# A change to a kernel

A Trainium2 kernel in Tile. Each change is traced through the code before it is run; then its result is given, and at the end why.

## The inputs

The reference program's inputs, by name, type and shape:

~~~text
x: float32 [8, 512, 2048]
ctx_4096: float32 [8, 512, 2048]
mask_Bx1x4096_ff1: float32 [8, 1, 2048]
g_xattn: float32 [1]
g_ffn: float32 [1]
L0_xattn_Wq: float32 [256, 512]
L0_xattn_bq: float32 [256]
L0_xattn_Wk: float32 [256, 512]
L0_xattn_bk: float32 [256]
L0_xattn_Wv: float32 [256, 512]
L0_xattn_bv: float32 [256]
L0_xattn_Wo: float32 [512, 256]
L0_xattn_bo: float32 [512]
L0_ffn_router_weight: float32 [64, 2048]
L0_ffn_router_bias: float32 [64]
L0_ffn_expert_bias: float32 [64, 2048]
~~~

## The kernel

This version passes the check below.

~~~python
import math
from contextlib import ExitStack
import concourse.bass as bass
import concourse.tile as tile
from concourse import mybir
from concourse.masks import make_identity
from concourse._compat import with_exitstack
F32 = mybir.dt.float32
BF16 = mybir.dt.bfloat16
AF = mybir.ActivationFunctionType
ALU = mybir.AluOpType
AX = mybir.AxisListType
PSUM = bass.MemoryType.PSUM
P = 128
EPS = 1e-5
NEG = -1e9
def bf16_terms(value, n):
    import ml_dtypes
    terms = []
    for _ in range(n):
        t = float(ml_dtypes.bfloat16(value))
        terms.append(t)
        value -= t
    assert value == 0.0
    return terms
@with_exitstack
def flamingo_gated_kernel(
    ctx: ExitStack,
    tc: tile.TileContext,
    x: bass.AP,
    c: bass.AP,
    masks: bass.AP,
    g_xattn: bass.AP,
    g_ffn: bass.AP,
    wqT: bass.AP,
    bq: bass.AP,
    wkT: bass.AP,
    bk: bass.AP,
    wvT: bass.AP,
    bv: bass.AP,
    woT: bass.AP,
    bo: bass.AP,
    rwT: bass.AP,
    rb: bass.AP,
    eb: bass.AP,
    out: bass.AP,
):
    nc = tc.nc
    B, D, S = x.shape
    DK = wqT.shape[1]
    E = eb.shape[0]
    H = 8
    DH = DK // H
    W = P
    NM = D // P
    NE = DK // P
    HR = P // DH
    CW = 512
    NCH = S // CW
    NPP = 2
    HW = NPP * W
    NH = CW // HW
    NK = S // P
    KC = CW // P
    NC = B * NCH
    NG = NC * NH
    SPB = NCH * NH
    SW = 512
    scale = 1.0 / math.sqrt(DH)
    const = ctx.enter_context(tc.tile_pool(name="const", bufs=1))
    work = ctx.enter_context(tc.tile_pool(name="work", bufs=2))
    small = ctx.enter_context(tc.tile_pool(name="small", bufs=2))
    ps_sc = ctx.enter_context(tc.tile_pool(name="ps_sc", bufs=1, space=PSUM))
    ps_tr = ctx.enter_context(tc.tile_pool(name="ps_tr", bufs=2, space=PSUM))
    ps_mm = ctx.enter_context(tc.tile_pool(name="ps_mm", bufs=2, space=PSUM))
    ctx.enter_context(tc.manual_schedule())
    def columns(ch):
        return slice((ch % NCH) * CW, (ch % NCH + 1) * CW)
    def rows_of(t, b, cs):
        return t[b, :, cs].rearrange("(m p) s -> p m s", p=P)
    raw, xn, cxs, mks, xr = {}, {}, {}, {}, {}
    def load_raw(b, i):
        m, j = i // (S // SW), i % (S // SW)
        t = work.tile([P, SW], F32, tag="raw", name=f"raw_{b}_{i}")
        nc.sync.dma_start(t, x[b, m * P : (m + 1) * P, j * SW : (j + 1) * SW])
        raw[b, i] = t
    def load_xn(ch):
        t = work.tile([P, NM, CW], F32, tag="xn", name=f"xn_{ch}")
        nc.sync.dma_start(t, rows_of(x, ch // NCH, columns(ch)))
        xn[ch] = t
    def load_cx(ch, h, queue=nc.sync, tag="cx"):
        t = work.tile([P, NM, HW], F32, tag=tag, name=f"cx_{ch}_{h}")
        s0 = (ch % NCH) * CW + h * HW
        queue.dma_start(t, rows_of(c, ch // NCH, slice(s0, s0 + HW)))
        cxs[ch, h] = t
    def load_mask(ch):
        t = work.tile([P, CW], F32, tag="mk", name=f"mk_{ch}", bufs=4)
        nc.sync.dma_start(t, masks[ch // NCH, :, columns(ch)].to_broadcast([P, CW]))
        mks[ch] = t
    def load_xr(ch, queue=nc.sync):
        t = work.tile([P, NM, CW], F32, tag="xr", name=f"xr_{ch}", bufs=6)
        queue.dma_start(t, rows_of(x, ch // NCH, columns(ch)))
        xr[ch] = t
    wv_sb = const.tile([P, NM, DK], F32, name="wv_sb")
    wq_sb = const.tile([P, NM, DK], F32, name="wq_sb")
    wk_sb = const.tile([P, NM, DK], F32, name="wk_sb")
    wo_sb = const.tile([P, NE, D], F32, name="wo_sb")
    rw_sb = const.tile([P, NK, E], F32, name="rw_sb")
    eb_sb = const.tile([2 * E, S], F32, name="eb_sb")
    bv_sb = const.tile([P, DK], F32, name="bv_sb")
    rb_sb = const.tile([P, E], F32, name="rb_sb")
    bq_sb = const.tile([P, NE], F32, name="bq_sb")
    bk_sb = const.tile([P, NE], F32, name="bk_sb")
    bo_sb = const.tile([P, NM], F32, name="bo_sb")
    gates = const.tile([P, 2], F32, name="gates")
    for j in range(NCH):
        xr[j] = work.tile([P, NM, CW], F32, tag="xr", name=f"xr_{j}", bufs=6)
    def load_first_x(m):
        for j in range(NCH):
            queue_ = nc.scalar if j >= NCH // 2 and m < NM - 1 else nc.sync
            queue_.dma_start(xr[j][:, m, :], x[0, m * P : (m + 1) * P, columns(j)])
    nc.sync.dma_start(wv_sb, wvT.rearrange("(m p) e -> p m e", p=P))
    load_cx(0, 0, nc.scalar)
    load_first_x(0)
    load_cx(0, 1)
    load_cx(1, 0, tag="o")
    nc.sync.dma_start(wq_sb, wqT.rearrange("(m p) e -> p m e", p=P))
    nc.scalar.dma_start(wk_sb, wkT.rearrange("(m p) e -> p m e", p=P))
    load_first_x(1)
    def load_rest():
        load_first_x(2)
        load_first_x(3)
        load_mask(0)
        nc.sync.dma_start(bv_sb, bv.partition_broadcast(P))
        with nc.allow_non_contiguous_dma(reason="short bias vectors onto partitions"):
            nc.sync.dma_start(bq_sb, bq.rearrange("(t p) -> p t", p=P))
            nc.sync.dma_start(bk_sb, bk.rearrange("(t p) -> p t", p=P))
            nc.sync.dma_start(bo_sb, bo.rearrange("(t p) -> p t", p=P))
        nc.sync.dma_start(gates[:, 0:1], g_xattn.partition_broadcast(P))
        nc.sync.dma_start(gates[:, 1:2], g_ffn.partition_broadcast(P))
        nc.sync.dma_start(rb_sb, rb.partition_broadcast(P))
        load_mask(1)
    def load_later_weights():
        nc.sync.dma_start(wo_sb, woT.rearrange("(t p) d -> p t d", p=P))
        nc.sync.dma_start(rw_sb, rwT.rearrange("(k p) e -> p k e", p=P))
        for i in range(2):
            nc.sync.dma_start(eb_sb[i * E : (i + 1) * E, :], eb)
    ident = const.tile([P, P], F32, name="ident")
    make_identity(nc, ident)
    ident2 = const.tile([P, E], F32, name="ident2")
    for i in range(2):
        nc.vector.tensor_copy(
            ident2[i * E : (i + 1) * E, :], ident[i * E : (i + 1) * E, i * E : (i + 1) * E]
        )
    ones = const.tile([P, P], F32, name="ones")
    nc.vector.memset(ones, 1.0 / S)
    negw = const.tile([P, P], BF16, name="negw")
    nc.vector.memset(negw, 0.0)
    terms = bf16_terms(NEG, 3)
    for r in range(HR):
        for i in reversed(range(3)):
            nc.vector.memset(negw[r * DH : r * DH + i + 1, :], terms[i])
    d1, d2 = slice(0, NM // 2), slice(NM // 2, NM)
    ws = [const.tile([P, NM // 2, DK], F32, name=f"ws{i}") for i in (1, 2, 4)]
    ws1, ws2, ws4 = ws
    w11, w12, w21, w22 = wk_sb[:, d1, :], wk_sb[:, d2, :], wq_sb[:, d1, :], wq_sb[:, d2, :]
    def weight_sums():
        nc.vector.tensor_tensor(ws1, w21, w22, ALU.add)
        nc.vector.tensor_tensor(ws2, ws1, w11, ALU.subtract)
        nc.vector.tensor_tensor(ws4, w12, ws2, ALU.subtract)
    def weight_sums_in_place():
        nc.vector.tensor_tensor(w21, w11, w21, ALU.subtract)
        nc.scalar.activation(w22, w22, AF.Copy, scale=-1.0)
    half = const.tile([P, NM], F32, name="half")
    nc.vector.memset(half, -0.5)
    tgates = const.tile([P, 2], F32, name="tgates")
    rwsum = const.tile([P, E], F32, name="rwsum")
    spare = const.tile([P, 1], F32, name="spare")
    def table_of_exps():
        nc.scalar.activation(spare, half[:, 0:1], AF.Exp)
    st1, ln1, st2, lns, nmrs = {}, {}, {}, {}, {}
    def aggregate(st, n, name, m0=0, m1=NM):
        if name not in lns:
            lns[name] = (
                small.tile([P, NM, 2], F32, tag="mv", name=f"mv{name}", bufs=4),
                small.tile([P, NM], F32, tag="var", name=f"v{name}"),
                small.tile([P, NM], F32, tag="rstd", name=f"rs{name}", bufs=4),
                small.tile([P, NM], F32, tag="newton", name=f"y{name}"),
                small.tile([P, NM], F32, tag="nmean", name=f"nmean{name}", bufs=4),
            )
        mv, v, r, y, nmean = lns[name]
        ms = slice(m0, m1)
        for m in range(m0, m1):
            nc.vector.bn_aggr(mv[:, m, :], st[:, m, :n, :])
        e = nc.gpsimd
        e.tensor_scalar(v[:, ms], mv[:, ms, 1], EPS, None, ALU.add)
        e.tensor_tensor(r[:, ms], v[:, ms], half[:, ms], ALU.pow)
        e.tensor_tensor(y[:, ms], r[:, ms], r[:, ms], ALU.mult)
        e.tensor_tensor(y[:, ms], y[:, ms], v[:, ms], ALU.mult)
        e.tensor_scalar(y[:, ms], y[:, ms], -0.5, 1.5, ALU.mult, ALU.add)
        e.tensor_tensor(r[:, ms], r[:, ms], y[:, ms], ALU.mult)
        e.tensor_scalar(nmean[:, ms], mv[:, ms, 0], -1.0, None, ALU.mult)
        if m1 == NM:
            del lns[name]
        return nmean, r
    def statistics(b, m, piece, x_):
        if b not in st1:
            st1[b] = small.tile([P, NM, S // 512, 6], F32, tag="st1", name=f"st1_{b}")
        nc.vector.bn_stats(st1[b][:, m, piece, :], x_)
    def stats_x(b, i):
        per = S // SW
        m, j = i // per, i % per
        t = raw.pop((b, i))
        for k in range(SW // 512):
            statistics(b, m, j * (SW // 512) + k, t[:, k * 512 : (k + 1) * 512])
    def shares_of_mean(b, ms=slice(0, NM)):
        if b not in nmrs:
            nmrs[b] = small.tile([P, NM], F32, tag="nmr", name=f"nmr_{b}")
        nmean, rs = ln1[b]
        nc.gpsimd.tensor_tensor(nmrs[b][:, ms], nmean[:, ms], rs[:, ms], ALU.mult)
    def norm(ch, ms=range(NM)):
        b = ch // NCH
        source = xr[ch] if ch < NCH else xn[ch]
        if ch not in xn:
            xn[ch] = work.tile([P, NM, CW], F32, tag="xn", name=f"xn_{ch}")
        for m in ms:
            nc.scalar.activation(
                xn[ch][:, m, :], source[:, m, :], AF.Identity,
                bias=nmrs[b][:, m : m + 1], scale=ln1[b][1][:, m : m + 1],
            )
    xts = {}
    c1, c2 = slice(0, CW // 2), slice(CW // 2, CW)
    def sums_of_x(ch, k):
        b11, b12 = xn[ch][:, d1, c1], xn[ch][:, d1, c2]
        b21, b22 = xn[ch][:, d2, c1], xn[ch][:, d2, c2]
        if k == 0:
            xts[ch] = work.tile([P, 3, NM // 2, CW // 2], F32, tag="xt", name=f"xt_{ch}", bufs=1)
        t2, t3, t4 = (xts[ch][:, i, :, :] for i in range(3))
        if k == 0:
            nc.gpsimd.tensor_tensor(t3, b22, b12, ALU.subtract)
        elif k == 1:
            nc.gpsimd.tensor_tensor(t2, t3, b11, ALU.add)
        else:
            nc.gpsimd.tensor_tensor(b12, b12, b11, ALU.subtract)
            nc.gpsimd.tensor_tensor(t4, t2, b21, ALU.subtract)
    qss, kss, vTs, m01s, mnegs = {}, {}, {}, {}, {}
    def mask(ch):
        m01 = work.tile([P, CW], F32, tag="m01", name=f"m01_{ch}", bufs=1)
        nc.vector.tensor_scalar(m01, mks[ch], 0.0, scale, ALU.is_gt, ALU.mult)
        mneg = work.tile([P, CW], BF16, tag="mneg", name=f"mneg_{ch}")
        nc.vector.tensor_scalar(mneg, m01, 0.0, None, ALU.is_equal)
        m01s[ch], mnegs[ch] = m01, mneg
    def new_queries_and_keys(ch):
        qss[ch] = work.tile([P, NE, CW], F32, tag="qs", name=f"qs_{ch}")
        kss[ch] = work.tile([P, NE, CW], F32, tag="ks", name=f"ks_{ch}")
    late = []
    def product(shape, name, r=None):
        if late:
            late.append(late.pop(0))
            r = late[0]
        if r is not None:
            return ps_sc.tile(shape, F32, tag=f"sc{r}", name=name)
        return ps_mm.tile(shape, F32, tag="mm", name=name)
    def first_queries_and_keys():
        parts = [(w, e, product([P, CW], f"pf_{i}_{e}", NE * i + e))
                 for i, w in enumerate((wq_sb, wk_sb)) for e in range(NE)]
        for m in range(NM):
            for i, (w, e, pt) in enumerate(parts):
                nc.tensor.matmul(
                    pt, w[:, m, e * P : (e + 1) * P], xn[0][:, m, :],
                    start=(m == 0), stop=(m == NM - 1),
                )
                if m < NM - 1:
                    continue
                if i < NE:
                    nc.scalar.activation(
                        qss[0][:, e, :], pt, AF.Identity, bias=bq_sb[:, e : e + 1]
                    )
                else:
                    nc.vector.scalar_tensor_tensor(
                        kss[0][:, e, :], pt, bk_sb[:, e : e + 1], m01s[0], ALU.add, ALU.mult
                    )
            yield
    def queries_and_keys(ch, e, between):
        es = slice(e * P, (e + 1) * P)
        x_, t_ = xn[ch], xts[ch]
        q, k = qss[ch][:, e, :], kss[ch][:, e, :]
        bq_, bk_ = bq_sb[:, e : e + 1], bk_sb[:, e : e + 1]
        s1, s5, u2, u4 = (
            work.tile([P, CW // 2], F32, tag=t, name=f"{t}_{ch}_{e}", bufs=1)
            for t in ("s1", "s5", "u2", "u4")
        )
        banks = [product([P, 2, CW // 2], f"qk_{ch}_{e}_0")]
        def block(i, w_, xb):
            out_ = banks[i // 2][:, i % 2, :]
            for j in range(NM // 2):
                nc.tensor.matmul(
                    out_, w_[:, j, es], xb[:, j, :], start=(j == 0), stop=(j == NM // 2 - 1)
                )
            return out_
        p1 = block(0, w11, x_[:, d1, c1])
        p6 = block(1, ws2, t_[:, 0, :, :])
        nc.vector.tensor_copy(s1, p1)
        nc.vector.tensor_tensor(u2, p6, s1, ALU.add)
        banks.append(product([P, 2, CW // 2], f"qk_{ch}_{e}_1"))
        p2 = block(2, w12, x_[:, d2, c1])
        p5 = block(3, ws1, x_[:, d1, c2])
        nc.vector.scalar_tensor_tensor(k[:, c1], p2, bk_, s1, ALU.add, ALU.add)
        nc.vector.tensor_copy(s5, p5)
        nc.gpsimd.tensor_tensor(u4, u2, s5, ALU.add)
        between(0)
        banks.append(product([P, 2, CW // 2], f"qk_{ch}_{e}_2"))
        p7 = block(4, w21, t_[:, 1, :, :])
        p3 = block(5, ws4, x_[:, d2, c2])
        u3 = work.tile([P, CW // 2], F32, tag="s1", name=f"u3_{ch}_{e}", bufs=1)
        nc.vector.scalar_tensor_tensor(u3, p7, bq_, u2, ALU.add, ALU.add)
        nc.gpsimd.tensor_tensor(q[:, c2], u3, s5, ALU.add)
        nc.vector.scalar_tensor_tensor(k[:, c2], p3, bk_, u4, ALU.add, ALU.add)
        between(1)
        banks.append(product([P, 2, CW // 2], f"qk_{ch}_{e}_3"))
        p4 = block(6, w22, t_[:, 2, :, :])
        nc.vector.tensor_tensor(q[:, c1], p4, u3, ALU.add)
        nc.vector.tensor_tensor(k, k, m01s[ch], ALU.mult)
    pvs = {}
    def values(ch, h, i, r=None):
        if (ch, h) not in pvs:
            pvs[ch, h] = product([P, NPP, DK], f"pv_{ch}_{h}", r)
        cx, pv = cxs[ch, h], pvs[ch, h]
        for m in range(NM):
            nc.tensor.matmul(
                pv[:, i, :], cx[:, m, i * W : (i + 1) * W], wv_sb[:, m, :],
                start=(m == 0), stop=(m == NM - 1),
            )
    def values_out(ch, h):
        pv = pvs.pop((ch, h))
        del cxs[ch, h]
        vT = work.tile([P, NPP, DK], F32, tag="vT", name=f"vT_{ch}_{h}", bufs=4)
        nc.vector.tensor_tensor(vT, pv, bv_sb[:, None, :].to_broadcast([P, NPP, DK]), ALU.add)
        vTs[ch, h] = vT
    pairs = {}
    def scores(g):
        ch, h = g // NH, g % NH
        sc = [ps_sc.tile([P, NPP, NE, W], F32, tag=f"sc{r}", name=f"sc_{g}_{r}") for r in range(HR)]
        rows = [slice(r * DH, (r + 1) * DH) for r in range(HR)]
        bias = mnegs[ch][:, h * HW : (h + 1) * HW].rearrange("p (a w) -> p a w", w=W)
        for r in range(HR):
            nc.tensor.matmul(
                sc[r], negw[rows[r], :],
                bias[rows[r], :, None, :].to_broadcast([DH, NPP, NE, W]),
                start=True, stop=False,
            )
        for i in range(NPP):
            ws = slice(h * HW + i * W, h * HW + (i + 1) * W)
            for e in range(NE):
                for r in range(HR):
                    nc.tensor.matmul(
                        sc[r][:, i, e, :], qss[ch][rows[r], e, ws], kss[ch][rows[r], e, ws],
                        start=False, stop=(i == NPP - 1 and e == NE - 1),
                    )
        nmx = small.tile([P, HR, NPP, NE], F32, tag="nmx", name=f"nmx_{g}")
        at = [work.tile([P, H, W], F32, tag="at", name=f"at_{g}_{i}", bufs=4) for i in range(NPP)]
        rsum = small.tile([P, NPP, H], F32, tag="rsum", name=f"rsum_{g}")
        pairs[g] = {"sc": sc, "nmx": nmx, "at": at, "rsum": rsum, "atT": {}}
    def maxima(g, rs):
        p = pairs[g]
        for r in rs:
            nc.vector.tensor_reduce(p["nmx"][:, r, :, :], p["sc"][r], AX.X, ALU.max, negate=True)
    def exps(g, q):
        p = pairs[g]
        i = q // 2
        for r in (2 * (q % 2), 2 * (q % 2) + 1):
            for e in range(NE):
                h = e * HR + r
                nc.scalar.activation(
                    p["at"][i][:, h, :], p["sc"][r][:, i, e, :], AF.Exp,
                    bias=p["nmx"][:, r, i, e : e + 1], accum_out=p["rsum"][:, i, h : h + 1],
                )
    def divide(g, i, engine=None):
        p = pairs[g]
        rs = p["rsum"][:, i, :]
        nc.vector.reciprocal(rs, rs)
        (engine or nc.gpsimd).tensor_tensor(
            p["at"][i], p["at"][i], rs[:, :, None].to_broadcast([P, H, W]), ALU.mult
        )
    os_ = {}
    def turn(g, k):
        p = pairs[g]
        i, e = k // NE, k % NE
        if e == 0:
            p["atT"][i] = work.tile([P, H, W], F32, tag="atT", name=f"atT_{g}_{i}")
        pt = ps_tr.tile([P, HR, W], F32, tag="tr", name=f"pt_{g}_{k}")
        for r in range(HR):
            nc.tensor.transpose(pt[:, r, :], p["at"][i][:, e * HR + r, :], ident)
        p["pt"] = pt
    def turned(g, k):
        p = pairs[g]
        i, e = k // NE, k % NE
        nc.scalar.copy(p["atT"][i][:, e * HR : (e + 1) * HR, :], p.pop("pt"))
    def weigh(g):
        p = pairs[g]
        ch, hf = g // NH, g % NH
        if late:
            pa = product([P, NE, NPP, W], f"pa_{g}")
        else:
            pa = ps_tr.tile([P, NE, NPP, W], F32, tag="tr", name=f"pa_{g}")
        for i in range(NPP):
            for h in range(H):
                e, r = h // HR, h % HR
                nc.tensor.matmul(
                    pa[r * DH : (r + 1) * DH, e, i, :], vTs[ch, hf][:, i, h * DH : (h + 1) * DH],
                    p["atT"][i][:, h, :], start=True, stop=True,
                )
        p["pa"] = pa
    def weighed(g):
        ch, hf = g // NH, g % NH
        if hf == 0:
            os_[ch] = work.tile([P, NE, CW], F32, tag="o", name=f"o_{ch}")
        nc.scalar.copy(
            os_[ch][:, :, hf * HW : (hf + 1) * HW],
            pairs[g]["pa"].rearrange("p e i w -> p e (i w)"),
        )
        del pairs[g], vTs[ch, hf]
    x1T, lgT, pos, pls = {}, {}, {}, {}
    whole = slice(0, CW)
    halves = [slice(i * HW, (i + 1) * HW) for i in range(NH)]
    def gelu(ch, cs=whole):
        o = os_[ch][:, :, cs]
        nc.scalar.activation(o, o, AF.Gelu)
    def attend(ch, m, cs=whole, r=None, engine=None, tag=("x1T", 4)):
        po = product([P, CW], f"po_{ch}_{m}_{cs.start}", r)
        for e in range(NE):
            nc.tensor.matmul(
                po[:, cs], wo_sb[:, e, m * P : (m + 1) * P], os_[ch][:, e, cs],
                start=(e == 0), stop=(e == NE - 1),
            )
        xc = xr[ch][:, m, cs]
        t = work.tile([P, CW], F32, tag=tag[0], name=f"t_{ch}_{m}_{cs.start}", bufs=tag[1])
        nc.vector.scalar_tensor_tensor(
            t[:, cs], po[:, cs], bo_sb[:, m : m + 1], mks[ch][:, cs], ALU.add, ALU.mult
        )
        (engine or nc.gpsimd).tensor_tensor(xc, t[:, cs], xc, ALU.add)
    st2n = {}
    def statistics2(ch, m, cs=whole):
        b = ch // NCH
        if b not in st2:
            st2[b] = small.tile([P, NM, NCH + 1, 6], F32, tag="st2", name=f"st2_{b}")
        n = st2n.get((b, m), 0)
        st2n[b, m] = n + 1
        nc.vector.bn_stats(st2[b][:, m, n, :], xr[ch][:, m, cs])
    def turn_x(ch, k, engine=None):
        px = ps_tr.tile([P, NM, P], F32, tag="tr", name=f"px_{ch}_{k}")
        for m in range(NM):
            nc.tensor.transpose(px[:, m, :], xr[ch][:, m, k * P : (k + 1) * P], ident)
        t = work.tile([P, NM, P], F32, tag="x1T", name=f"x1T_{ch}_{k}", bufs=4)
        if engine is nc.vector:
            nc.vector.tensor_copy(t, px)
        else:
            nc.scalar.copy(t, px)
        x1T[ch, k] = t
    def logits(ch, ms=slice(0, NM)):
        pl = product([P, D], f"pl_{ch}_{ms.start}")
        for k in range(KC):
            rows = slice((k % 2) * E, (k % 2 + 1) * E)
            nc.tensor.matmul(
                pl[rows, ms.start * P : ms.stop * P], rw_sb[:, (ch % NCH) * KC + k, :],
                x1T[ch, k][:, ms, :].rearrange("p m d -> p (m d)"),
                start=(k < 2), stop=(k >= KC - 2),
            )
        if ms.stop == NM:
            for k in range(KC):
                del x1T[ch, k]
        pls[ch] = pl
    def logits_out(ch, ms=slice(0, NM)):
        b = ch // NCH
        ds = slice(ms.start * P, ms.stop * P)
        pl = pls.pop(ch)[:, ds]
        if ch % NCH == 0:
            lgT[b] = work.tile([P, D], F32, tag="lgT", name=f"lgT_{b}", bufs=1)
            nc.vector.tensor_copy(lgT[b], pl)
        else:
            nc.vector.tensor_tensor(lgT[b][:, ds], pl, lgT[b][:, ds], ALU.add)
    experts = {}
    def gather(b, ms=range(NM)):
        t = experts[b]
        if 0 in ms:
            t["pg"] = ps_tr.tile([P, NM, E], F32, tag="tr", name=f"pg_{b}")
            t["lg"] = small.tile([P, NM, E], F32, tag="lg", name=f"lg_{b}", bufs=1)
        for m in ms:
            nc.tensor.matmul(
                t["pg"][:, m, :], lgT[b][:, m * P : (m + 1) * P], ident2, start=True, stop=True
            )
    def gathered(b):
        t = experts[b]
        nc.scalar.copy(t["lg"], t["pg"])
        t["pg"] = t["lg"]
    def choose(b):
        t = experts[b]
        lg, rs = t["lg"], t["rs"]
        for m in range(NM):
            nc.vector.scalar_tensor_tensor(
                lg[:, m, :], t["pg"][:, m, :], rs[:, m : m + 1], rb_sb, ALU.mult, ALU.add
            )
        nm = small.tile([P, NM], F32, tag="nm", name=f"nm_{b}")
        nc.vector.tensor_reduce(nm, lg, AX.X, ALU.max, negate=True)
        es = small.tile([P, NM], F32, tag="es", name=f"es_{b}")
        t.update(es=es, nm=nm)
    def choose_exps(b):
        t = experts[b]
        lg, es, nm = t["lg"], t["es"], t["nm"]
        for m in range(NM):
            nc.scalar.activation(
                lg[:, m, :], lg[:, m, :], AF.Exp, bias=nm[:, m : m + 1],
                accum_out=es[:, m : m + 1],
            )
    def select(b):
        t = experts[b]
        lg, es = t["lg"], t["es"]
        nc.vector.reciprocal(es, es)
        nc.vector.tensor_tensor(lg, lg, es[:, :, None].to_broadcast([P, NM, E]), ALU.mult)
        top = small.tile([P, NM, 8], F32, tag="top", name=f"top_{b}")
        rest = small.tile([P, NM, E], F32, tag="rest", name=f"rest_{b}", bufs=1)
        for m in range(NM):
            nc.vector.max(top[:, m, :], lg[:, m, :])
        a = small.tile([P, NM], F32, tag="xa", name=f"xa_{b}")
        d = small.tile([P, NM], F32, tag="xd", name=f"xd_{b}")
        nc.vector.tensor_reduce(a, top, AX.X, ALU.add)
        for m in range(NM):
            nc.vector.match_replace(rest[:, m, :], top[:, m, :], lg[:, m, :], 0.0)
        nc.vector.tensor_tensor(rest, lg, rest, ALU.subtract)
        nc.gpsimd.tensor_tensor(a, a, t["rs"], ALU.mult)
        nc.gpsimd.tensor_scalar_mul(a, a, tgates[:, 1:2])
        nc.gpsimd.tensor_tensor(d, a, t["nmean"], ALU.mult)
        nc.gpsimd.tensor_scalar(a, a, 1.0, None, ALU.add)
        t.update(a=a, d=d, rest=rest)
    def turn_weights(b):
        t = experts[b]
        rest = t.pop("rest")
        wT = small.tile([P, NM // 2, P], F32, tag="wT", name=f"wT_{b}", bufs=1)
        pw = product([P, NM // 2, P], f"pw_{b}", None if late else 1)
        for mp in range(NM // 2):
            nc.tensor.transpose(
                pw[:, mp, :], rest[:, 2 * mp : 2 * mp + 2, :].rearrange("p m e -> p (m e)"), ident
            )
        nc.scalar.activation(wT, pw, AF.Copy, scale=tgates[:, 1:2])
        t["wT"] = wT
    def scale_x(b, k, rows=range(2), engine=None):
        t = experts[b]
        j, mp = k // 2, k % 2
        for i in rows:
            m = 2 * mp + i
            xc = xr[b * NCH + j][:, m, :]
            a, d = t["a"][:, m : m + 1], t["d"][:, m : m + 1]
            if engine is nc.scalar:
                nc.scalar.activation(xc, xc, AF.Identity, bias=d, scale=a)
            else:
                nc.gpsimd.tensor_scalar(xc, xc, a, d, ALU.mult, ALU.add)
    held = {}
    def mix(b, k, hold=False):
        t = experts[b]
        j, mp = k // 2, k % 2
        js = slice(j * CW, (j + 1) * CW)
        held[b, k] = []
        for i in range(2):
            rows = slice(i * E, (i + 1) * E)
            pt = product([P, CW], f"pb_{b}_{k}_{i}")
            nc.tensor.matmul(pt, t["wT"][rows, mp, :], eb_sb[rows, js], start=True, stop=True)
            held[b, k].append(pt)
        if not hold:
            added(b, k)
    def added(b, k, queues=(nc.sync,)):
        j, mp = k // 2, k % 2
        ch = b * NCH + j
        n = 2 // len(queues)
        for i, pt in enumerate(held.pop((b, k))):
            xc = xr[ch][:, 2 * mp + i, :]
            nc.vector.tensor_tensor(xc, pt, xc, ALU.add)
            if (i + 1) % n == 0:
                ms = slice(2 * mp + i + 1 - n, 2 * mp + i + 1)
                queues[i // n].dma_start(rows_of(out, b, columns(ch))[:, ms, :], xr[ch][:, ms, :])
        if mp == 1:
            del xr[ch]
    def mix_with_x(b, k):
        t = experts[b]
        j, mp = k // 2, k % 2
        pb = [product([P, CW], f"pb_{b}_{k}_{i}") for i in range(2)]
        for i in range(2):
            nc.tensor.matmul(
                pb[i], ident, xr[b * NCH + j][:, 2 * mp + i, :], start=True, stop=False
            )
        for i in range(2):
            rows = slice(i * E, (i + 1) * E)
            nc.tensor.matmul(
                pb[i], t["wT"][rows, mp, :], eb_sb[rows, j * CW : (j + 1) * CW],
                start=False, stop=True,
            )
        held[b, k] = pb
    def mixed_with_x(b, k, i):
        j, m = k // 2, 2 * (k % 2) + i
        ch = b * NCH + j
        nc.scalar.copy(xr[ch][:, m, :], held[b, k][i])
        nc.sync.dma_start(rows_of(out, b, columns(ch))[:, m, :], xr[ch][:, m, :])
    projections = first_queries_and_keys()
    for i in range(NPP):
        values(0, 0, i)
    new_queries_and_keys(0)
    load_rest()
    nc.scalar.activation(spare, half[:, 0:1], AF.Identity)
    for i in range(NPP):
        values(0, 1, i)
    pvs[1, 0] = ps_tr.tile([P, NPP, DK], F32, tag="tr", name="pv_1_0")
    for i in range(NPP):
        values(1, 0, i)
    for m in range(NM):
        for j in range(NCH):
            statistics(0, m, j, xr[j][:, m, :])
        ln1[0] = aggregate(st1[0], S // 512, "1_0", m, m + 1)
        shares_of_mean(0, slice(m, m + 1))
        norm(0, (m,))
        norm(1, (m,))
        if m == NM - 1:
            mask(0)
            weight_sums()
            values_out(0, 0)
            values_out(0, 1)
            values_out(1, 0)
        next(projections)
    st1.pop(0)
    for k in range(3):
        sums_of_x(1, k)
    weight_sums_in_place()
    load_cx(1, 1)
    load_later_weights()
    nc.scalar.activation(tgates, gates, AF.Tanh)
    nc.vector.tensor_scalar_mul(bo_sb, bo_sb, tgates[:, 0:1])
    NPIECE = NM * S // SW
    queue = [(b, i) for b in range(1, B) for i in range(NPIECE)]
    for i in range(2):
        load_raw(*queue.pop(0))
    def router_sums():
        nc.vector.tensor_reduce(rwsum, rw_sb.rearrange("p k e -> p e k"), AX.X, ALU.add)
    def centre_router():
        pr = ps_tr.tile([P, E], F32, tag="tr", name="pr")
        nc.tensor.matmul(pr, ones, rwsum, start=True, stop=True)
        nc.vector.tensor_tensor(
            rw_sb, rw_sb, pr[:, None, :].to_broadcast([P, NK, E]), ALU.subtract
        )
    LAG = 12
    PER = NPIECE // SPB
    last = NC - 1
    pieces_left = [(b, i) for b in range(1, B) for i in range(NPIECE)]
    for g in range(NG - NH):
        ch, h = g // NH, g % NH
        even = h == 0
        nxt = ch + 1
        g1 = g - 1 if g >= 1 else None
        g2 = g - 2 if g >= 2 else None
        n_pieces = [2, 2, 4, 4, 4][g] if g < 5 else PER
        pieces = [pieces_left.pop(0) for _ in range(n_pieces) if pieces_left]
        mb, mk = (g - LAG) // SPB, (g - LAG) % SPB
        steps = [mk] if mb >= 0 else []
        xch = ch - 2 if even and ch >= 2 else None
        lch = ch - 2 if not even and ch >= 2 else None
        pch = ch - 1 if not even and ch >= 1 else None
        vals = [] if (nxt, h) in ((1, 0), (last, NH - 1)) else [(nxt, h)]
        b4 = ch // NCH - 1
        fin = g % SPB if b4 >= 0 else None
        def turn_(k):
            if g1 is not None:
                turn(g1, k)
                turned(g1, k)
        def turn_x_(k):
            if xch is not None:
                turn_x(xch, k)
        if even:
            if nxt > 1:
                load_cx(nxt, 1)
            if nxt < last and nxt + 1 >= NCH:
                load_xn(nxt + 1)
        elif nxt < last:
            load_cx(nxt + 1, 0)
        if even and NCH <= ch - 1:
            load_xr(ch - 1)
        scores(g)
        if g2 is not None:
            weigh(g2)
            weighed(g2)
        maxima(g, (0, 1))
        maxima(g, (2, 3))
        def read_x(n):
            for b, i in pieces[:n]:
                stats_x(b, i)
                if queue:
                    load_raw(*queue.pop(0))
            del pieces[:n]
        exps(g, 0)
        if even:
            if xch is not None:
                for m in (2, 3):
                    attend(xch, m)
                del os_[xch], mks[xch]
            exps(g, 1)
            exps(g, 2)
            if g > 0:
                mask(nxt)
            turn_(0)
            turn_(1)
            exps(g, 3)
            if fin != 4:
                for k in steps:
                    scale_x(mb, k)
            if g > 0:
                divide(g, 0)
            if g == 0:
                load_mask(2)
        else:
            exps(g, 1)
            if lch is not None:
                logits(lch)
                logits_out(lch)
            turn_(0)
            exps(g, 2)
            exps(g, 3)
            for k in steps:
                scale_x(mb, k)
            if g > 1:
                divide(g, 0)
            b1 = g // SPB + 1
            if g % SPB == 5 and b1 < B:
                ln1[b1] = aggregate(st1.pop(b1), S // 512, f"1_{b1}")
                shares_of_mean(b1)
        def between(i):
            if even:
                if g == 0 and i == 0:
                    divide(g, 0)
                    mask(nxt)
                turn_x_(i)
            elif i == 0:
                if g == 1:
                    divide(g, 0)
                turn_(1)
                if fin == 3:
                    gather(b4)
                    gathered(b4)
                if pch is not None:
                    gelu(pch)
            else:
                turn_(2)
                if pch is not None and nxt < last:
                    load_mask(nxt + 1)
        if even:
            new_queries_and_keys(nxt)
        queries_and_keys(nxt, h, between)
        if fin == 3:
            choose(b4)
        divide(g, 1)
        if not even and nxt < last:
            if (nxt + 1) % NCH == 0:
                norm(nxt + 1)
            sums_of_x(nxt + 1, 0)
        if fin == 4:
            select(b4)
        def stats():
            sch = xch if fin != 4 else None
            if fin == 5:
                sch = ch - 2
            if sch is not None:
                for m in range(NM):
                    statistics2(sch, m)
            read_x(PER)
        if fin != 4:
            stats()
        if fin == 2:
            nmean, rs = aggregate(st2.pop(b4), NCH, f"2_{b4}")
            experts[b4] = {"nmean": nmean, "rs": rs}
        if even:
            turn_x_(2)
            for c_, h_ in vals:
                values(c_, h_, 0, 0)
                turn_(2)
                values(c_, h_, 1)
            if not vals:
                turn_(2)
            if nxt < last and (nxt + 1) % NCH:
                norm(nxt + 1, (0, 1))
            for c_, h_ in vals:
                values_out(c_, h_)
            if fin == 4:
                stats()
            if fin == 4:
                turn_weights(b4)
            turn_x_(3)
            turn_(3)
            if nxt < last and (nxt + 1) % NCH:
                norm(nxt + 1, (2, 3))
            if fin == 4:
                for k in steps:
                    scale_x(mb, k)
        else:
            turn_(3)
            if pch is not None:
                table_of_exps()
            if fin == 3:
                choose_exps(b4)
            for c_, h_ in vals:
                values(c_, h_, 0, 0)
                values(c_, h_, 1)
                values_out(c_, h_)
            if pch is not None:
                for m in (0, 1):
                    attend(pch, m, r=m + 1)
            if nxt < last:
                sums_of_x(nxt + 1, 1)
                sums_of_x(nxt + 1, 2)
        if g == 1:
            nc.scalar.activation(wo_sb, wo_sb, AF.Copy, scale=tgates[:, 0:1])
        if g == 2:
            router_sums()
        if g == 3:
            centre_router()
        read_x(len(pieces))
        for k in steps:
            mix(mb, k)
    z, b, h0 = last, B - 1, NG - NH
    g = h0 + 1
    t_raw = ("raw", 2)
    def turn_(g_, *ks):
        for k in ks:
            turn(g_, k)
            turned(g_, k)
    load_xr(z - 1)
    for k in (2, 3):
        scale_x(b - 1, k)
    scores(h0)
    weigh(h0 - 2)
    weighed(h0 - 2)
    maxima(h0, (0, 1))
    maxima(h0, (2, 3))
    exps(h0, 0)
    exps(h0, 1)
    for m in (2, 3):
        attend(z - 2, m, tag=t_raw)
    divide(h0, 0)
    turn_(h0 - 1, 0, 1)
    exps(h0, 2)
    mix(b - 1, 2)
    turn_(h0 - 1, 2)
    exps(h0, 3)
    turn_(h0 - 1, 3)
    turn_x(z - 2, 0, nc.vector)
    turn_x(z - 2, 1, nc.vector)
    divide(h0, 1)
    values(z, 1, 0)
    scores(g)
    weigh(h0 - 1)
    weighed(h0 - 1)
    maxima(g, (0, 1))
    maxima(g, (2, 3))
    turn_(h0, 0)
    exps(g, 0)
    values(z, 1, 1)
    values_out(z, 1)
    turn_(h0, 1)
    exps(g, 1)
    divide(g, 0)
    turn_x(z - 2, 2, nc.vector)
    exps(g, 2)
    mix(b - 1, 3)
    load_xr(z)
    exps(g, 3)
    divide(g, 1)
    turn_(h0, 2)
    turn_x(z - 2, 3, nc.vector)
    turn_(h0, 3)
    gelu(z - 1)
    weigh(h0)
    weighed(h0)
    for k in (4, 5):
        scale_x(b - 1, k)
    logits(z - 2)
    logits_out(z - 2)
    for m in range(NM):
        statistics2(z - 2, m)
    turn_(g, 0, 1)
    late += [0, 1, 2, 3, None, None]
    for m in (0, 1):
        attend(z - 1, m, tag=t_raw)
    turn_(g, 2, 3)
    weigh(g)
    weighed(g)
    gelu(z)
    for m in (2, 3):
        attend(z - 1, m, tag=t_raw)
    for k in (6, 7):
        scale_x(b - 1, k)
    mix(b - 1, 4)
    table_of_exps()
    xz = work.tile([P, KC, NM, P], F32, tag="xn", name="xz")
    for k in range(KC):
        x1T[z, k] = xz[:, k, :, :]
    def turn_last(m):
        px = ps_tr.tile([P, KC, P], F32, tag="tr", name=f"px_{z}_m{m}")
        for k in range(KC):
            nc.tensor.transpose(px[:, k, :], xr[z][:, m, k * P : (k + 1) * P], ident)
        nc.scalar.copy(xz[:, :, m, :], px)
    for m in (0, 1):
        attend(z, m, engine=nc.vector, tag=t_raw)
        statistics2(z - 1, m)
        statistics2(z, m)
        turn_x(z - 1, m)
    mix(b - 1, 5)
    attend(z, 2, engine=nc.vector, tag=t_raw)
    turn_x(z - 1, 2)
    attend(z, 3, engine=nc.vector, tag=t_raw)
    for m in (2, 3):
        statistics2(z - 1, m)
        statistics2(z, m)
    experts[b] = dict(zip(("nmean", "rs"), aggregate(st2.pop(b), NCH, f"2_{b}")))
    turn_x(z - 1, 3)
    turn_last(0)
    turn_last(1)
    logits(z - 1)
    logits_out(z - 1)
    turn_last(2)
    turn_last(3)
    most = slice(0, NM - 1)
    logits(z, most)
    logits_out(z, most)
    logits(z, slice(NM - 1, NM))
    logits_out(z, slice(NM - 1, NM))
    gather(b, range(NM - 1))
    gather(b, (NM - 1,))
    for k in (6, 7):
        mix_with_x(b - 1, k)
    choose(b)
    choose_exps(b)
    mixed_with_x(b - 1, 6, 0)
    mixed_with_x(b - 1, 6, 1)
    mixed_with_x(b - 1, 7, 0)
    select(b)
    turn_weights(b)
    mixed_with_x(b - 1, 7, 1)
    for k in range(2 * NCH):
        scale_x(b, k, (0,), nc.scalar)
        scale_x(b, k, (1,))
    for k in range(2 * NCH):
        mix(b, k, hold=True)
        added(b, k, {0: (nc.sync,) * 2, 2 * NCH - 1: (nc.sync, nc.scalar)}.get(k, (nc.sync,)))
_TRANSPOSED = ["L0_xattn_Wq", "L0_xattn_Wk", "L0_xattn_Wv", "L0_xattn_Wo", "L0_ffn_router_weight"]
_INS = [
    "x", "ctx_4096", "mask_Bx1x4096_ff1", "g_xattn", "g_ffn",
    "L0_xattn_Wq", "L0_xattn_bq", "L0_xattn_Wk", "L0_xattn_bk", "L0_xattn_Wv", "L0_xattn_bv",
    "L0_xattn_Wo", "L0_xattn_bo",
    "L0_ffn_router_weight", "L0_ffn_router_bias", "L0_ffn_expert_bias",
]
_OUT = ((8, 512, 2048), "float32")
def kernel(**inputs):
    import numpy as np
    import concourse.bacc as bacc
    from concourse.bass_utils import run_bass_kernel_spmd
    nc = bacc.Bacc("TRN2", target_bir_lowering=False, num_devices=1)
    arrays, args = {}, []
    for name in _INS:
        a = np.asarray(inputs[name])
        a = np.ascontiguousarray(a.T if name in _TRANSPOSED else a)
        arrays[f"in_{name}"] = a
        args.append(
            nc.dram_tensor(f"in_{name}", a.shape, mybir.dt.from_np(a.dtype), kind="ExternalInput").ap()
        )
    shape, dtype = _OUT
    res = nc.dram_tensor(
        "out_dram", shape, mybir.dt.from_np(np.dtype(dtype)), kind="ExternalOutput"
    ).ap()
    with tile.TileContext(nc) as tc:
        flamingo_gated_kernel(tc, *args, res)
    r = run_bass_kernel_spmd(nc, [arrays], core_ids=[0])
    return r.results[0]["out_dram"]
~~~

## The check

Each version is built for the chip and then run in the instruction-level simulator with its race detector on. The run must end, and the outputs must be finite and agree with the reference within bounds. A version can fail by a data race, a semaphore race, a deadlock, NaN or inf, wrong values, a read of memory that it has not written, or a refusal by the build. The simulator fills memory that was never written with NaN and refuses most reads of bytes that still belong to an earlier tile. Tile gives a tile its slot at its first write; tiles of one tag take their slots in the order in which the code first writes them, while other ready work may be reordered; a deadlock over slots is found when the kernel is built.

## Change 1, to the kernel above

~~~diff
--- before.py
+++ after.py
@@ -480,10 +480,12 @@
         else:
             nc.vector.tensor_tensor(lgT[b][:, ds], pl, lgT[b][:, ds], ALU.add)
     experts = {}
+    def span(ms):
+        return slice(ms[0], ms[-1] + 1)
     def gather(b, ms=range(NM)):
         t = experts[b]
+        t["pg"] = ps_tr.tile([P, NM, E], F32, tag="tr", name=f"pg_{b}_{ms[0]}")
         if 0 in ms:
-            t["pg"] = ps_tr.tile([P, NM, E], F32, tag="tr", name=f"pg_{b}")
             t["lg"] = small.tile([P, NM, E], F32, tag="lg", name=f"lg_{b}", bufs=1)
         for m in ms:
             nc.tensor.matmul(
@@ -493,56 +495,59 @@
         t = experts[b]
         nc.scalar.copy(t["lg"], t["pg"])
         t["pg"] = t["lg"]
-    def choose(b):
+    def choose(b, ms=range(NM)):
         t = experts[b]
-        lg, rs = t["lg"], t["rs"]
-        for m in range(NM):
+        if 0 in ms:
+            t["nm"] = small.tile([P, NM], F32, tag="nm", name=f"nm_{b}")
+            t["es"] = small.tile([P, NM], F32, tag="es", name=f"es_{b}")
+        lg, rs, s = t["lg"], t["rs"], span(ms)
+        for m in ms:
             nc.vector.scalar_tensor_tensor(
                 lg[:, m, :], t["pg"][:, m, :], rs[:, m : m + 1], rb_sb, ALU.mult, ALU.add
             )
-        nm = small.tile([P, NM], F32, tag="nm", name=f"nm_{b}")
-        nc.vector.tensor_reduce(nm, lg, AX.X, ALU.max, negate=True)
-        es = small.tile([P, NM], F32, tag="es", name=f"es_{b}")
-        t.update(es=es, nm=nm)
-    def choose_exps(b):
+        nc.vector.tensor_reduce(t["nm"][:, s], lg[:, s, :], AX.X, ALU.max, negate=True)
+    def choose_exps(b, ms=range(NM)):
         t = experts[b]
         lg, es, nm = t["lg"], t["es"], t["nm"]
-        for m in range(NM):
+        for m in ms:
             nc.scalar.activation(
                 lg[:, m, :], lg[:, m, :], AF.Exp, bias=nm[:, m : m + 1],
                 accum_out=es[:, m : m + 1],
             )
-    def select(b):
+    def select(b, ms=range(NM)):
         t = experts[b]
-        lg, es = t["lg"], t["es"]
-        nc.vector.reciprocal(es, es)
-        nc.vector.tensor_tensor(lg, lg, es[:, :, None].to_broadcast([P, NM, E]), ALU.mult)
-        top = small.tile([P, NM, 8], F32, tag="top", name=f"top_{b}")
-        rest = small.tile([P, NM, E], F32, tag="rest", name=f"rest_{b}", bufs=1)
-        for m in range(NM):
+        if 0 in ms:
+            t["top"] = small.tile([P, NM, 8], F32, tag="top", name=f"top_{b}")
+            t["rest"] = small.tile([P, NM, E], F32, tag="rest", name=f"rest_{b}", bufs=1)
+            t["a"] = small.tile([P, NM], F32, tag="xa", name=f"xa_{b}")
+            t["d"] = small.tile([P, NM], F32, tag="xd", name=f"xd_{b}")
+        s = span(ms)
+        lg, es, top, rest, a, d = (t[n] for n in ("lg", "es", "top", "rest", "a", "d"))
+        nc.vector.reciprocal(es[:, s], es[:, s])
+        nc.vector.tensor_tensor(
+            lg[:, s, :], lg[:, s, :], es[:, s, None].to_broadcast([P, len(ms), E]), ALU.mult
+        )
+        for m in ms:
             nc.vector.max(top[:, m, :], lg[:, m, :])
-        a = small.tile([P, NM], F32, tag="xa", name=f"xa_{b}")
-        d = small.tile([P, NM], F32, tag="xd", name=f"xd_{b}")
-        nc.vector.tensor_reduce(a, top, AX.X, ALU.add)
-        for m in range(NM):
+        nc.vector.tensor_reduce(a[:, s], top[:, s, :], AX.X, ALU.add)
+        for m in ms:
             nc.vector.match_replace(rest[:, m, :], top[:, m, :], lg[:, m, :], 0.0)
-        nc.vector.tensor_tensor(rest, lg, rest, ALU.subtract)
-        nc.gpsimd.tensor_tensor(a, a, t["rs"], ALU.mult)
-        nc.gpsimd.tensor_scalar_mul(a, a, tgates[:, 1:2])
-        nc.gpsimd.tensor_tensor(d, a, t["nmean"], ALU.mult)
-        nc.gpsimd.tensor_scalar(a, a, 1.0, None, ALU.add)
-        t.update(a=a, d=d, rest=rest)
-    def turn_weights(b):
+        nc.vector.tensor_tensor(rest[:, s, :], lg[:, s, :], rest[:, s, :], ALU.subtract)
+        nc.gpsimd.tensor_tensor(a[:, s], a[:, s], t["rs"][:, s], ALU.mult)
+        nc.gpsimd.tensor_scalar_mul(a[:, s], a[:, s], tgates[:, 1:2])
+        nc.gpsimd.tensor_tensor(d[:, s], a[:, s], t["nmean"][:, s], ALU.mult)
+        nc.gpsimd.tensor_scalar(a[:, s], a[:, s], 1.0, None, ALU.add)
+    def turn_weights(b, mps=range(NM // 2)):
         t = experts[b]
-        rest = t.pop("rest")
-        wT = small.tile([P, NM // 2, P], F32, tag="wT", name=f"wT_{b}", bufs=1)
-        pw = product([P, NM // 2, P], f"pw_{b}", None if late else 1)
-        for mp in range(NM // 2):
+        rest, s = t["rest"], span(mps)
+        if 0 in mps:
+            t["wT"] = small.tile([P, NM // 2, P], F32, tag="wT", name=f"wT_{b}", bufs=1)
+        pw = product([P, NM // 2, P], f"pw_{b}_{mps[0]}", None if late else 1)
+        for mp in mps:
             nc.tensor.transpose(
                 pw[:, mp, :], rest[:, 2 * mp : 2 * mp + 2, :].rearrange("p m e -> p (m e)"), ident
             )
-        nc.scalar.activation(wT, pw, AF.Copy, scale=tgates[:, 1:2])
-        t["wT"] = wT
+        nc.scalar.activation(t["wT"][:, s, :], pw[:, s, :], AF.Copy, scale=tgates[:, 1:2])
     def scale_x(b, k, rows=range(2), engine=None):
         t = experts[b]
         j, mp = k // 2, k % 2
@@ -554,24 +559,18 @@
                 nc.scalar.activation(xc, xc, AF.Identity, bias=d, scale=a)
             else:
                 nc.gpsimd.tensor_scalar(xc, xc, a, d, ALU.mult, ALU.add)
-    held = {}
-    def mix(b, k, hold=False):
+    def mix(b, k, queues=(nc.sync,)):
         t = experts[b]
         j, mp = k // 2, k % 2
-        js = slice(j * CW, (j + 1) * CW)
-        held[b, k] = []
+        ch, js = b * NCH + j, slice(j * CW, (j + 1) * CW)
+        pts = []
         for i in range(2):
             rows = slice(i * E, (i + 1) * E)
             pt = product([P, CW], f"pb_{b}_{k}_{i}")
             nc.tensor.matmul(pt, t["wT"][rows, mp, :], eb_sb[rows, js], start=True, stop=True)
-            held[b, k].append(pt)
-        if not hold:
-            added(b, k)
-    def added(b, k, queues=(nc.sync,)):
-        j, mp = k // 2, k % 2
-        ch = b * NCH + j
+            pts.append(pt)
         n = 2 // len(queues)
-        for i, pt in enumerate(held.pop((b, k))):
+        for i, pt in enumerate(pts):
             xc = xr[ch][:, 2 * mp + i, :]
             nc.vector.tensor_tensor(xc, pt, xc, ALU.add)
             if (i + 1) % n == 0:
@@ -579,26 +578,6 @@
                 queues[i // n].dma_start(rows_of(out, b, columns(ch))[:, ms, :], xr[ch][:, ms, :])
         if mp == 1:
             del xr[ch]
-    def mix_with_x(b, k):
-        t = experts[b]
-        j, mp = k // 2, k % 2
-        pb = [product([P, CW], f"pb_{b}_{k}_{i}") for i in range(2)]
-        for i in range(2):
-            nc.tensor.matmul(
-                pb[i], ident, xr[b * NCH + j][:, 2 * mp + i, :], start=True, stop=False
-            )
-        for i in range(2):
-            rows = slice(i * E, (i + 1) * E)
-            nc.tensor.matmul(
-                pb[i], t["wT"][rows, mp, :], eb_sb[rows, j * CW : (j + 1) * CW],
-                start=False, stop=True,
-            )
-        held[b, k] = pb
-    def mixed_with_x(b, k, i):
-        j, m = k // 2, 2 * (k % 2) + i
-        ch = b * NCH + j
-        nc.scalar.copy(xr[ch][:, m, :], held[b, k][i])
-        nc.sync.dma_start(rows_of(out, b, columns(ch))[:, m, :], xr[ch][:, m, :])
     projections = first_queries_and_keys()
     for i in range(NPP):
         values(0, 0, i)
@@ -846,10 +825,10 @@
     turn_(h0 - 1, 2)
     exps(h0, 3)
     turn_(h0 - 1, 3)
+    divide(h0, 1)
+    values(z, 1, 0)
     turn_x(z - 2, 0, nc.vector)
     turn_x(z - 2, 1, nc.vector)
-    divide(h0, 1)
-    values(z, 1, 0)
     scores(g)
     weigh(h0 - 1)
     weighed(h0 - 1)
@@ -861,23 +840,22 @@
     values_out(z, 1)
     turn_(h0, 1)
     exps(g, 1)
-    divide(g, 0)
     turn_x(z - 2, 2, nc.vector)
-    exps(g, 2)
     mix(b - 1, 3)
     load_xr(z)
-    exps(g, 3)
-    divide(g, 1)
+    divide(g, 0)
     turn_(h0, 2)
+    exps(g, 2)
     turn_x(z - 2, 3, nc.vector)
     turn_(h0, 3)
-    gelu(z - 1)
-    weigh(h0)
-    weighed(h0)
-    for k in (4, 5):
-        scale_x(b - 1, k)
+    exps(g, 3)
+    scale_x(b - 1, 4)
     logits(z - 2)
     logits_out(z - 2)
+    divide(g, 1)
+    weigh(h0)
+    gelu(z - 1)
+    weighed(h0)
     for m in range(NM):
         statistics2(z - 2, m)
     turn_(g, 0, 1)
@@ -885,15 +863,16 @@
     for m in (0, 1):
         attend(z - 1, m, tag=t_raw)
     turn_(g, 2, 3)
+    attend(z - 1, 2, tag=t_raw)
     weigh(g)
     weighed(g)
     gelu(z)
-    for m in (2, 3):
-        attend(z - 1, m, tag=t_raw)
-    for k in (6, 7):
-        scale_x(b - 1, k)
+    table_of_exps()
+    attend(z - 1, 3, tag=t_raw)
     mix(b - 1, 4)
-    table_of_exps()
+    scale_x(b - 1, 5)
+    for m in (0, 1):
+        statistics2(z - 1, m)
     xz = work.tile([P, KC, NM, P], F32, tag="xn", name="xz")
     for k in range(KC):
         x1T[z, k] = xz[:, k, :, :]
@@ -902,49 +881,61 @@
         for k in range(KC):
             nc.tensor.transpose(px[:, k, :], xr[z][:, m, k * P : (k + 1) * P], ident)
         nc.scalar.copy(xz[:, :, m, :], px)
-    for m in (0, 1):
-        attend(z, m, engine=nc.vector, tag=t_raw)
-        statistics2(z - 1, m)
-        statistics2(z, m)
-        turn_x(z - 1, m)
-    mix(b - 1, 5)
-    attend(z, 2, engine=nc.vector, tag=t_raw)
-    turn_x(z - 1, 2)
-    attend(z, 3, engine=nc.vector, tag=t_raw)
-    for m in (2, 3):
-        statistics2(z - 1, m)
-        statistics2(z, m)
-    experts[b] = dict(zip(("nmean", "rs"), aggregate(st2.pop(b), NCH, f"2_{b}")))
-    turn_x(z - 1, 3)
+    def rows_known(ms):
+        nmean, rs = aggregate(st2[b], NCH, f"2_{b}", ms[0], ms[-1] + 1)
+        experts.setdefault(b, {}).update(nmean=nmean, rs=rs)
+    up, low = range(NM // 2), range(NM // 2, NM)
+    attend(z, 0, engine=nc.vector, tag=t_raw)
+    statistics2(z, 0)
+    turn_x(z - 1, 0)
+    attend(z, 1, engine=nc.vector, tag=t_raw)
+    statistics2(z, 1)
+    for k in range(1, KC):
+        turn_x(z - 1, k)
+    rows_known(up)
+    scale_x(b - 1, 6)
     turn_last(0)
     turn_last(1)
     logits(z - 1)
     logits_out(z - 1)
+    mix(b - 1, 5)
+    logits(z, slice(0, NM // 2))
+    logits_out(z, slice(0, NM // 2))
+    attend(z, 2, engine=nc.vector, tag=t_raw)
+    gather(b, up)
+    attend(z, 3, engine=nc.vector, tag=t_raw)
+    choose(b, up)
+    choose_exps(b, up)
     turn_last(2)
+    mix(b - 1, 6)
+    for m in low:
+        statistics2(z - 1, m)
+        statistics2(z, m)
+    rows_known(low)
+    select(b, up)
     turn_last(3)
-    most = slice(0, NM - 1)
-    logits(z, most)
-    logits_out(z, most)
-    logits(z, slice(NM - 1, NM))
-    logits_out(z, slice(NM - 1, NM))
-    gather(b, range(NM - 1))
-    gather(b, (NM - 1,))
-    for k in (6, 7):
-        mix_with_x(b - 1, k)
-    choose(b)
-    choose_exps(b)
-    mixed_with_x(b - 1, 6, 0)
-    mixed_with_x(b - 1, 6, 1)
-    mixed_with_x(b - 1, 7, 0)
-    select(b)
-    turn_weights(b)
-    mixed_with_x(b - 1, 7, 1)
-    for k in range(2 * NCH):
-        scale_x(b, k, (0,), nc.scalar)
-        scale_x(b, k, (1,))
-    for k in range(2 * NCH):
-        mix(b, k, hold=True)
-        added(b, k, {0: (nc.sync,) * 2, 2 * NCH - 1: (nc.sync, nc.scalar)}.get(k, (nc.sync,)))
+    scale_x(b - 1, 7)
+    logits(z, slice(NM // 2, NM))
+    logits_out(z, slice(NM // 2, NM))
+    turn_weights(b, (0,))
+    gather(b, low)
+    choose(b, low)
+    choose_exps(b, low)
+    for j in range(NCH):
+        scale_x(b, 2 * j, (0,), nc.scalar)
+        scale_x(b, 2 * j, (1,))
+    mix(b, 0)
+    mix(b, 2)
+    select(b, low)
+    mix(b, 4)
+    mix(b, 6)
+    mix(b - 1, 7)
+    turn_weights(b, (1,))
+    for j in range(NCH):
+        scale_x(b, 2 * j + 1, (0,), nc.scalar)
+        scale_x(b, 2 * j + 1, (1,))
+    for j in range(NCH):
+        mix(b, 2 * j + 1, (nc.sync,) if j < NCH - 1 else (nc.sync, nc.scalar))
 _TRANSPOSED = ["L0_xattn_Wq", "L0_xattn_Wk", "L0_xattn_Wv", "L0_xattn_Wo", "L0_ffn_router_weight"]
 _INS = [
     "x", "ctx_4096", "mask_Bx1x4096_ff1", "g_xattn", "g_ffn",
~~~

### Trace

1. The diff, hunk by hunk.
 - `span`, `gather`: one `pg` tile (PSUM tag `tr`, 2 slots) per call. `lg` (1 slot) only when `0 in ms`.
 - `choose`, `choose_exps`, `select`, `turn_weights`: work on slices of m. `nm`, `es`, `top`, `rest`, `a`, `d`, `wT` are made on the first slice. `rest` and `wT` have `bufs=1`.
 - `mix` absorbs `added` and takes `queues`. `held`, `mix_with_x`, `mixed_with_x` are removed.
 - Tail, first part: `divide`, `values`, `turn_x`, `exps`, `gelu`, `weigh`, `scale_x` and `attend` are reordered.
 - Tail, second part: `rows_known` aggregates in two halves. Logits, gather, choose, select and turn of the last batch are split into `up` (m 0, 1) and `low` (m 2, 3). `mix(b - 1, 6)`, `mix(b - 1, 7)` and the `mix(b, ·)` calls get new places.

2. New slices. `es[:, s, None].to_broadcast([P, len(ms), E])` gives [128, 2, E] for a half, matching `lg[:, s, :]`. `tensor_reduce(t["nm"][:, s], lg[:, s, :], AX.X, ...)` gives [128, 2]. GpSimd touches only `a`, `d`, `rs`, `nmean` and `tgates`, all in SBUF. With the default `range(NM)`, `span` is 0:4 and the loop's calls for earlier batches do the former work. Shapes close.

3. Names. Are `t["es"]`, `t["nm"]`, `t["rest"]` and `t["a"]` present before use? `choose(b, up)` contains m = 0 and creates the first two; `select(b, up)` creates the others and precedes `scale_x(b, 0)`. `rest` stays in the dict instead of being popped; the next batch has a dict of its own. `experts.setdefault(b, {}).update(nmean=..., rs=...)` precedes `choose(b, up)`. Closed.

4. Statistics of the last batch, b = 7, z = 31. Chunk 28 is counted in the loop at fin 5 (`sch = ch - 2` with ch = 30), chunk 29 after `logits_out(z - 2)`. For m 0, 1, `statistics2(z - 1, m)` and `statistics2(z, 0)`, `statistics2(z, 1)` precede `rows_known(up)`: four entries, as `st[:, m, :n, :]` with n = NCH = 4 needs. For m 2, 3 both come before `rows_known(low)`. `aggregate` keeps `lns["2_7"]` after the first half (m1 = 2) and deletes it after the second. Closed.

5. Logits halves. `logits(z, slice(0, 2))` reads `xz[:, k, 0:2, :]`, written by `turn_last(0)` and `turn_last(1)`. `logits_out(z-1)` adds into `lgT` first. `x1T[z, k]` is deleted only at `ms.stop == NM`. `gather(b, up)` reads columns 0:256 of `lgT`, complete by then; `gather(b, low)` comes after the second half's `logits_out`. Each call holds its own `pg`, and `choose` reads the current one before the next `gather` replaces the name. Tag `tr` order: `px_31_m1`, `pg_7_0`, `px_31_m2`, `px_31_m3`, `pg_7_2`. `px_31_m3` needs `pg_7_0` released, whose readers are in `choose(b, up)`, already issued. Closed.

6. First part of the tail. `load_xr(z)` needs the slot of chunk 25 (6 slots), whose last users are in `mix(b - 1, 3)` just before it. `weighed(h0)` first writes `o_31`, needing `o_29`, last read by `attend(z - 2, 2)` and `attend(z - 2, 3)` earlier. `pv_31_1` in tag `mm` is drained by `values_out(z, 1)` before `mix(b - 1, 3)`. No cycle found here.

7. Single-slot tags across batches 6 and 7. `lg_6`: last read by `select(6)` in the loop, before `lg_7`. `rest_6`: last read by `turn_weights(6)` in the loop. `wT_6`: read by every `mix(6, k)` through `t["wT"][rows, mp, :]`, the last now being `mix(b - 1, 7)`. Where does `wT_7` get its first write against that read?

8. The new tail order is:
 `turn_weights(b, (0,))`, `gather(b, low)`, `choose`, `choose_exps`, `scale_x`, `mix(b, 0)`, `mix(b, 2)`, `select(b, low)`, `mix(b, 4)`, `mix(b, 6)`, `mix(b - 1, 7)`, `turn_weights(b, (1,))`.
 With mps = (0,), `t["wT"] = small.tile([P, NM // 2, P], F32, tag="wT", name=f"wT_{b}", bufs=1)` makes `wT_7`, and `nc.scalar.activation(t["wT"][:, s, :], pw[:, s, :], AF.Copy, ...)` is its first write. The one slot still belongs to `wT_6` until all its accessors are done, and the matmuls of `mix(6, 7)` read `wT_6[rows, 1, :]`. So this activation waits for those matmuls. In the old tail the two `mix_with_x(b - 1, k)` calls, the last readers of `wT_6`, stood before `turn_weights(b)`; for k = 7 that order is now reversed.

9. Can the matmuls of `mix(6, 7)` run without `wT_7`? In code order on TensorE, `mix(7, 0)`, `mix(7, 2)`, `mix(7, 4)` and `mix(7, 6)` come ahead, each reading `wT_7[rows, 0, :]`. In that order TensorE stops at `mix(7, 0)`, waiting for an activation that waits for `mix(6, 7)`: a cycle.

10. Could reordering of ready work rescue it? `tc.manual_schedule()` without `engines=` already keeps every engine in code order; the product slots tie them as well. After `late += [0, 1, 2, 3, None, None]` the sequence of tags is sc1, sc2, sc3, mm, mm, sc0, repeating. Counting calls:
 - attends of z-1 m 0, 1, 2 are 1–3, `pa` is 4, attend m 3 is 5, `mix(6, 4)` is 6, 7;
 - attends of z m 0, 1 are 8, 9, logits z-1 is 10, `mix(6, 5)` is 11, 12, logits z upper is 13, attends 14, 15, `mix(6, 6)` is 16, 17;
 - lower logits is 18, `pw_7_0` is 19 (sc1), `mix(7, 0)` is 20, 21 (sc2, sc3), `mix(7, 2)` is 22, 23 (mm, mm), `mix(7, 4)` is 24, 25, `mix(7, 6)` is 26, 27, `mix(6, 7)` is 28, 29 (mm, mm).
 Tiles 28 and 29 share tag `mm` with 22 and 23, and tiles of a tag are first written in code order. The matmuls of `mix(6, 7)` therefore follow those of `mix(7, 2)`, which need `wT_7`. The cycle survives reordering.

11. Remaining places. `del xr[ch]` at mp == 1 happens after the even k of every chunk, and `scale_x(b, 2 * j + 1)` precedes the odd mixes, so no missing name arises. The upper `turn_weights` transposes `rest[:, 0:2]`, written by `select(b, up)`. The second half of `wT` is written before its readers. No earlier refusal appears in these lines.

12. Weighing. The cycle is: first write of `wT_7` → release of `wT_6` → matmuls of `mix(6, 7)` → tag `mm` behind `mix(7, 2)` → `wT_7`. It holds on every schedule and is a slot deadlock, which is found when the kernel is built. The forecast is a deadlock over the single `wT` slot.

Verdict before the run: it deadlocks (chance of passing: 3 in 100).

### Result

The version deadlocked.

~~~text
DeadlockException: Deadlock detected!
Tile wT_7_13453 (needed by I-13456, InstActivation from kernel.py::550) is waiting for a slot of tag 'wT' of pool 'small' (bufs=1); all of that tag's slots are held by wT_6_12714.
If the tiles on a line above must be live at the same time, raise bufs= for their tag or give some of them another tag.
  line 964, in kernel: with tile.TileContext(nc) as tc:
~~~

## Trying a fix

Steps 8 to 10 found this: `wT_7_13453` is the tile that the activation of `turn_weights(b, (0,))` first writes, here I-13456, and `wT_6_12714` holds the only slot (bufs=1) for `mix(b - 1, 7)`. The repair must put that last reader ahead of the write.

~~~diff
--- before.py
+++ after.py
@@ -918,4 +918,5 @@
     logits(z, slice(NM // 2, NM))
     logits_out(z, slice(NM // 2, NM))
+    mix(b - 1, 7)
     turn_weights(b, (0,))
     gather(b, low)
@@ -930,5 +931,4 @@
     mix(b, 4)
     mix(b, 6)
-    mix(b - 1, 7)
     turn_weights(b, (1,))
     for j in range(NCH):
~~~

With `mix(b - 1, 7)` first, every reader of `wT_6` precedes the first write of `wT_7`, and `scale_x(b - 1, 7)` still comes before it. No tile is added. The product tags shift: `mix(b - 1, 7)` takes calls 19 and 20, `pw_7_0` takes 21, and `pw_7_1` keeps call 30; each holder is drained earlier in the code. A second fault behind the deadlock, in the split statistics or expert selection, is the remaining risk, and looks small. Chance of passing: 90 in 100.

The patched version passed the check.

The run confirms that moving `mix(b - 1, 7)` ahead of `turn_weights(b, (0,))` removes the deadlock and uncovers no second fault in the check; it was not run on a chip. The patch cures the fault. It gives up one placement of the change, that of this mix between `mix(b, 6)` and `turn_weights(b, (1,))`. Putting the reader first is not the only repair, though the try says that it must be: as the message hints, `wT_7` could take another tag instead, for example `s1` of the pool `work`, whose 1 KiB slot is free by then.

## Why change 1 failed

The rule that decides the case is that a tag with `bufs=1` lends its one slot to a new tile only after the last use of the old one. It comes from the code's `bufs=1` and from the check's terms for slots. Before the change, both `mix_with_x(b - 1, k)` calls stood before `turn_weights(b)`, so the order of the code itself kept the two tiles apart.

On a chip. The build stops while the instructions are being ordered, so no program exists and nothing reaches a chip.

The trace in hindsight. Steps 7 to 9 decided it and hold: the single slot, the late reader and the cycle through the activation. The counts of step 10 hold when redone; its extra tie over `mm` is sound in the code, but the message lists no wait on that tag, so no run shows it. The patched version passes with the rest of the change in place, which bears out, for the check, the findings of steps 2 to 6 and 11 that those places hold no fault.

To carry over. When code is reordered so that a new tile is first written before the last use of an older tile of its tag, check that the tag has a slot for each, or that no remaining use of the older tile has to wait for the new one.
